# A change to a kernel

A Trainium2 kernel in raw Bass. Each change is traced through the code before it is run; then its result is given, and at the end why.

## The inputs

From the reference program:

~~~python
kernel_name = 'mk_recurrent_d1_jaxref_r4_ec451e'
_drawn_inputs = setup_inputs
def setup_inputs(seed: int=0):
    np.random.seed(seed)
    _w = jnp.asarray
    def _L0_attn_setup():
        import jax, jax.numpy as jnp
        import numpy as np
        B, S, D = (4, 512, 256)
        key = jax.random.key(seed)
        kx, kq, kk, kv = jax.random.split(key, 4)
        bound = float(np.sqrt(6.0 / (D + D)))
        return {'x': jax.random.normal(kx, (B, S, D), dtype=jnp.float32), 'WQ': jax.random.uniform(kq, (D, D), jnp.float32, -bound, bound), 'WK': jax.random.uniform(kk, (D, D), jnp.float32, -bound, bound), 'WV': jax.random.uniform(kv, (D, D), jnp.float32, -bound, bound)}
    _L0_attn_in = _L0_attn_setup()
    def _L0_ffn_setup():
        import jax, jax.numpy as jnp
        import numpy as np
        E = 8
        G = 4
        LG = 2
        TOPK = 2
        ROUTE_SCALE = 1.0
        def _grouped_mm(x, w, counts):
            counts = counts.astype(jnp.int32)
            if hasattr(jax.lax, 'ragged_dot'):
                return jax.lax.ragged_dot(x, w, counts)
            offs = jnp.cumsum(counts)
            eid = jnp.searchsorted(offs, jnp.arange(x.shape[0]), side='right')
            oh = jax.nn.one_hot(eid, w.shape[0], dtype=x.dtype)
            return jnp.einsum('nd,ne,edh->nh', x, oh, w)
        key = jax.random.key(seed)
        ks = jax.random.split(key, 8)
        bs, slen, dim, hid, shid = (2, 512, 256, 128, 256)
        std = 0.02
        return {'x': jax.random.normal(ks[0], (bs, slen, dim), jnp.float32), 'w_gate': jax.random.normal(ks[1], (E, dim), jnp.float32) * std, 'w1': jax.random.normal(ks[2], (E, dim, hid), jnp.float32) * std, 'w2': jax.random.normal(ks[3], (E, hid, dim), jnp.float32) * std, 'w3': jax.random.normal(ks[4], (E, dim, hid), jnp.float32) * std, 'sw1': jax.random.normal(ks[5], (shid, dim), jnp.float32) * std, 'sw2': jax.random.normal(ks[6], (dim, shid), jnp.float32) * std, 'sw3': jax.random.normal(ks[7], (shid, dim), jnp.float32) * std, 'expert_bias': jnp.zeros((E,), jnp.float32)}
    _L0_ffn_in = _L0_ffn_setup()
    _d = {'L0_attn_x': _L0_attn_in['x'], 'L0_attn_WQ': _L0_attn_in['WQ'], 'L0_attn_WK': _L0_attn_in['WK'], 'L0_attn_WV': _L0_attn_in['WV'], 'L0_ffn_w_gate': _L0_ffn_in['w_gate'], 'L0_ffn_w1': _L0_ffn_in['w1'], 'L0_ffn_w2': _L0_ffn_in['w2'], 'L0_ffn_w3': _L0_ffn_in['w3'], 'L0_ffn_sw1': _L0_ffn_in['sw1'], 'L0_ffn_sw2': _L0_ffn_in['sw2'], 'L0_ffn_sw3': _L0_ffn_in['sw3'], 'L0_ffn_expert_bias': _L0_ffn_in['expert_bias']}
    _x0 = _d['L0_attn_x']
    _d['L0_attn_x'] = jax.random.normal(jax.random.fold_in(jax.random.key(seed), 1), (8, 512, 256), dtype=_x0.dtype)
    del _x0
    return _d
def setup_inputs(seed=0):
    import zlib
    import numpy as np
    out = dict(_drawn_inputs(seed))
    spreads = {'L0_ffn_expert_bias': (0.0, 0.8)}
    factors = {'L0_attn_WQ': 8.0,
     'L0_attn_WK': 8.0,
     'L0_attn_WV': 8.0,
     'L0_ffn_w_gate': 8.0,
     'L0_ffn_w1': 8.0,
     'L0_ffn_w2': 8.0,
     'L0_ffn_w3': 8.0,
     'L0_ffn_sw1': 8.0,
     'L0_ffn_sw2': 8.0,
     'L0_ffn_sw3': 8.0}
    for name, (base, spread) in spreads.items():
        noise = np.random.default_rng([zlib.crc32(name.encode()), seed]).standard_normal(out[name].shape)
        drawn = base * np.exp(spread * noise) if base else spread * noise
        out[name] = jnp.asarray(drawn.astype(out[name].dtype))
    for name, factor in factors.items():
        out[name] = (out[name] * factor).astype(out[name].dtype)
    return out
~~~

## The kernel

This version passes the check below. Parts that the changes do not touch are left out, as marked.

~~~python
from contextlib import ExitStack
import concourse.bass as bass
import concourse.mybir as mybir
F32 = mybir.dt.float32
F32R = mybir.dt.float32r
BF16 = mybir.dt.bfloat16
ALU = mybir.AluOpType
ACT = mybir.ActivationFunctionType
AX = mybir.AxisListType
P = 128
EPS = 1e-5
MASKED = -3.0e38
DROPPED = 1.0e38
def build(nc, x, WQ, WK, WV, w_gate, w1, w2, w3, sw1, sw2, sw3, expert_bias, out):
    B, S, D = x.shape
    E, _, H = w1.shape
    T = S // P
    C = D // P
    NT = B * T
    NTOK = B * S
    VG = D + E
    K = 2
    NR = NT * K
    RB = NR // B
    RG = RB // 2
    PAIRS = E * E
    G = 4
    assert S == 512 and D == 256 and H == P and E == 8 and PAIRS == 64 and RG == 4
    with ExitStack() as ctx:
        def sb(name, shape, dt=F32):
            return ctx.enter_context(nc.sbuf_tensor(name, shape, dt))
        def sem(name):
            return ctx.enter_context(nc.semaphore(name))
        bank = [ctx.enter_context(nc.psum_tensor(f"bank{i}", [P, 512], F32)) for i in range(8)]
# ... lines 35 to 38 left out
        ident = sb("ident", [P, P])
        ident_bf = sb("ident_bf", [P, P], BF16)
        causal_bf = sb("causal_bf", [P, P], BF16)
        zero_bf = sb("zero_bf", [P, D], BF16)
        ones_bf = sb("ones_bf", [P, P], BF16)
        before = sb("before", [P, G, G])
# ... lines 45 to 51 left out
        upper = sb("upper", [P, 1])
        pair_of_partition = sb("pair_of_partition", [P, 1])
        bias_bc = sb("bias_bc", [P, E])
        raw_qkv = sb("raw_qkv", [P, 3, C, D])
# ... lines 56 to 75 left out
        XT, VV, QT, PT = 2 * C * S, 2 * 2 * T * VG, 2 * C * S, 2 * 2 * S
# ... lines 77 to 80 left out
        SW, HT, SS, OH, PO = 2 * 3 * C * D, 2 * C * S, 2 * RG * 2 * H, RG * P, 2 * RG * PAIRS
        assert SW + HT + SS + 2 * OH + PO + P <= XT + VV + QT + PT
        part_end = [0]
        def part(n):
            part_end[0] += n
            return arena[:, part_end[0] - n:part_end[0]]
        swT = part(SW).rearrange("p (h w c d) -> p h w c d", h=2, w=3, c=C)
        A_stack = part(P)
        assert part_end[0] <= XT + VV // 2
        hT = part(HT).rearrange("p (h c s) -> p h c s", h=2, c=C)
        silu_split = part(SS).rearrange("p (g r h d) -> p g r h d", g=2, r=RG, h=2)
        one_hot_T = part(2 * OH).rearrange("p (g s) -> p g s", g=2)
        pair_one_hot = part(PO).rearrange("p (g r s) -> p g r s", g=2, r=RG)
        A_T = sb("A_T", [P, P], F32R)
        B_T = sb("B_T", [P, PAIRS])
        xn8 = sb("xn8", [P, C, 8])
        w13_flat = w13[:, :, :, :, :].rearrange("p a e c h -> p (a e c h)")
        h_silu = w13_flat[:, 0:C * S].rearrange("p (c s) -> p c s", c=C)
        h_full = w13_flat[:, C * S:2 * C * S].rearrange("p (c s) -> p c s", c=C)
        gate = w13_flat[:, 2 * C * S:3 * C * S].rearrange("p (t d) -> p t d", t=T)
        row_silu = w13_flat[:, 3 * C * S:4 * C * S].rearrange("p (g r d) -> p g r d", g=2, r=RG)
        w_rows = sb("w_rows", [P, NR])
        pair_rows = sb("pair_rows", [P, NR], BF16)
        gs = sb("gs", [P, NT, G])
        l_max = sb("l_max", [P, NT])
        l_sum = sb("l_sum", [P, NT])
        l_inv = sb("l_inv", [P, NT])
        raw_flat = raw_qkv[:, :, :, :].rearrange("p n c d -> p (n c d)")
        RT = NT * E
        ra, rb, rc, rs = [raw_flat[:, n * RT:(n + 1) * RT].rearrange("p (t e) -> p t e", e=E) for n in range(4)]
        scratch_end = [4 * RT]
        def scratch(n):
            scratch_end[0] += n
            return raw_flat[:, scratch_end[0] - n:scratch_end[0]]
        beats = scratch(T * G * 2 * G).rearrange("p (t g u h) -> p t g u h", t=T, g=G, u=2)
        rank = scratch(T * G).rearrange("p (t g) -> p t g", t=T)
        left = scratch(T * E).rearrange("p (t e) -> p t e", t=T)
        best = scratch(T * E).rearrange("p (t e) -> p t e", t=T)
        picked = scratch(T * K * E).rearrange("p (t k e) -> p t k e", t=T, k=K)
        w_picked = scratch(T * K * E).rearrange("p (t k e) -> p t k e", t=T, k=K)
        largest = scratch(T)
        e_of = sb("e_of", [P, NT, K])
        at_least = sb("at_least", [P, NT, K, E], BF16)
        ends = sb("ends", [P, E])
        at_or_past = raw_flat[:, 0:NR * (E - 1)].rearrange("p (r e) -> p r e", e=E - 1)
        g_of = raw_flat[:, 2 * RT:2 * RT + NR]
        sum_w, pair_out = raw_flat[:, 0:H], raw_flat[:, H:H + PAIRS]
        names = """x0_half0 x0_half1 w_loaded x_loaded out_stored0 out_stored1 last_stored experts_loaded
            const_part const_ready wq_turned wq_ready wk_ready m_summed m_hi_ready m_ready wvg_hi wvg_ready gate_turned
            stats_part stats_done rstd_part rstd_done centered xn0_tiles xn_done x_turned x_hi x_lo
            v_summed v_hi v_lo logits_kept q_summed q_hi q_lo scores_done max_done exp_done
            p_turned pT_hi pT_lo pv_done inv_done attn_kept
            sw_turned sw_hi sw_ready xn8_ready tables_summed b_kept a_split a_turned a_ready
            route logits_max shifted route_exp inv_sum scored counted rows_ready
            h1_done h3_done h_silu_done h_mult_done h_hi h_lo o_done gate_done gated summed0 summed1
            bc_done one_hot_done gathered rows_silu rows_hi rows_lo pair_one_hot_done accumulated0 accumulated1
            inv_part wqk_loaded sum_ready sum_turned pairs_ready last_tile_done last_gate_done last_gated last_added last_summed bias_loaded""".split()
        s = {n: sem(n) for n in names}
        x_v = x.rearrange("b (t p) d -> b p t d", p=P)
        out_v = out.rearrange("b (t p) d -> b p t d", p=P)
        block = ctx.enter_context(nc.Block())
        LOOP1 = B - 2
        LAST_PIECES = (slice(0, 2), slice(2, 3), slice(3, 4))
        WARM_UP = 18
        ROUTE = 20
        ROUTED = 2 + ROUTE * B
        def sequence(i):
            return 0 if i == B - 1 else i + 1
        @block.sync
        def _(sp):
            def load_x(b, slot_b):
                sp.dma_start(x_ring[:, slot_b % 2, :, :], x_v[b, :, :, :]).then_inc(s["x_loaded"], 16)
            for half in range(2):
                t2 = slice(2 * half, 2 * half + 2)
                sp.dma_start(x_ring[:, 0, t2, :], x_v[0, :, t2, :]).then_inc(s[f"x0_half{half}"], 16)
            for n, w in enumerate((WQ, WK)):
                sp.dma_start(raw_qkv[:, n, :, :], w.rearrange("(c p) k -> p c k", p=P)).then_inc(s["wqk_loaded"], 16)
            sp.dma_start(raw_qkv[:, 2, :, :], WV.rearrange("(c p) k -> p c k", p=P)).then_inc(s["w_loaded"], 16)
            sp.dma_start(raw_gate[:, :], w_gate).then_inc(s["w_loaded"], 16)
            sp.dma_start(bias_bc[:, :], expert_bias.unsqueeze(0).to_broadcast([P, E])).then_inc(s["bias_loaded"], 16)
            load_x(1, 1)
            def step(b):
                sp.wait_ge(s["xn_done"], b + 1)
                sp.wait_ge(s["x_loaded"], 16 * b + 16)
                load_x(b + 2, b)
            step(0)
            for n, w in enumerate((sw1, sw3, sw2)):
                sp.dma_start(raw_sw[:, n, :, :], w.rearrange("(c p) k -> p c k", p=P)).then_inc(s["experts_loaded"], 16)
            for n, w in enumerate((w1, w3)):
                sp.dma_start(w13[:, n, :, :, :], w.rearrange("e (c p) h -> p e c h", p=P)).then_inc(s["experts_loaded"], 16)
            sp.dma_start(w2_sb[:, :, :], w2.rearrange("e h d -> h e d")).then_inc(s["experts_loaded"], 16)
            for b in range(1, LOOP1):
                step(b)
            def store(i):
                sp.wait_ge(s[f"summed{i % 2}"], 16 * (i // 2 + 1))
                sp.dma_start(out_v[sequence(i), :, :, :], x_ring[:, i % 2, :, :]).then_inc(s[f"out_stored{i % 2}"], 16)
            for i in range(B - 2):
                store(i)
            sp.wait_ge(s["out_stored1"], 16 * (B // 2 - 1))
            load_x(sequence(B - 1), B - 1)
            store(B - 2)
            for n in (1, 0, 2):
                tiles = LAST_PIECES[n]
                if n == 0:
                    sp.wait_ge(s["last_added"], 1)
                else:
                    sp.wait_ge(s["last_summed"], n)
                sp.dma_start(out_v[0, :, tiles, :], x_ring[:, (B - 1) % 2, tiles, :]).then_inc(s["last_stored"], 16)
            sp.wait_ge(s["out_stored0"], 16 * (B // 2))
            sp.wait_ge(s["last_stored"], 16 * len(LAST_PIECES))
        @block.gpsimd
        def _(pool):
            def made(ins):
                ins.then_inc(s["const_part"], 1)
            made(nc.gpsimd.memset(ident[:, :], 0.0))
            made(nc.gpsimd.memset(causal_bf[:, :], 0.0))
# ... lines 197 to 208 left out
            pool.wait_ge(s["const_part"], 10)
            nc.gpsimd.tensor_copy(ident_bf[:, :], ident[:, :]).then_inc(s["const_ready"], 1)
            def rstd_of(b):
                pool.wait_ge(s["stats_done"], b + 1)
                nc.gpsimd.tensor_tensor(var_eps[:, :], mv[:, :, 1], eps[:, :], ALU.add).then_inc(s["rstd_part"], 1)
                pool.wait_ge(s["rstd_part"], b + 1)
                if b > 0:
                    pool.wait_ge(s["xn_done"], b)
                nc.gpsimd.tensor_tensor(rstd[:, :], var_eps[:, :], neg_half[:, :], ALU.pow).then_inc(s["rstd_done"], 1)
            def normalise(n, half):
                t2 = slice(2 * half, 2 * half + 2)
                if half == 0:
                    pool.wait_ge(s["x_turned"], C * n)
                nc.gpsimd.tensor_tensor(xn[:, t2, :], x_ring[:, n % 2, t2, :], mv[:, t2, 0:1].to_broadcast([P, 2, D]),
                                        ALU.subtract).then_inc(s["centered"], 1)
                pool.wait_ge(s["centered"], 2 * n - 3 + half)
                ins = nc.gpsimd.tensor_tensor(xn[:, t2, :], xn[:, t2, :], rstd[:, t2].unsqueeze(2).to_broadcast([P, 2, D]),
                                              ALU.mult)
                if half == 1:
                    ins.then_inc(s["xn_done"], 1)
            def iota(dst, pattern, base, mult):
                nc.gpsimd.iota(dst, pattern=pattern, base=base, channel_multiplier=mult,
                               allow_small_or_imprecise_dtypes=True).then_inc(s["const_ready"], 1)
            rstd_of(0)
            iota(iota_e[:, :], [[1, E]], 0, 0)
# ... lines 234 to 237 left out
            def keep_logits(b):
                pool.wait_ge(s["v_lo"], T * (b + 1))
                nc.gpsimd.tensor_tensor(logits[:, bass.ds(b * T, T), :], v_ring[:, b % 2, 0, :, D:VG].bitcast(F32),
                                        v_ring[:, b % 2, 1, :, D:VG].bitcast(F32), ALU.add).then_inc(s["logits_kept"], 1)
            def shift_logits(b):
                tiles = bass.ds(b * T, T)
                pool.wait_ge(s["logits_max"], b + 1)
                nc.gpsimd.tensor_tensor(ra[:, tiles, :], logits[:, tiles, :], l_max[:, tiles].unsqueeze(2).to_broadcast([P, T, E]),
                                        ALU.subtract).then_inc(s["shifted"], 1)
            def score(b):
                tiles = bass.ds(b * T, T)
                pool.wait_ge(s["inv_sum"], b + 1)
                nc.gpsimd.tensor_tensor(rc[:, tiles, :], rb[:, tiles, :], l_inv[:, tiles].unsqueeze(2).to_broadcast([P, T, E]),
                                        ALU.mult).then_inc(s["scored"], 1)
                pool.wait_ge(s["scored"], 3 * b + 1)
                nc.gpsimd.tensor_tensor(rs[:, tiles, :], rc[:, tiles, :], bias_bc[:, :].unsqueeze(1).to_broadcast([P, T, E]),
                                        ALU.add).then_inc(s["scored"], 1)
                pool.wait_ge(s["scored"], 3 * b + 2)
                both = rs[:, tiles, :].rearrange("p t (g u) -> p t g u", u=2)
                nc.gpsimd.tensor_tensor(gs[:, tiles, :], both[:, :, :, 0], both[:, :, :, 1], ALU.add).then_inc(s["scored"], 1)
            rstd_of(1)
            keep_logits(0)
            pool.wait_ge(s["bias_loaded"], 16)
            for b in range(0, LOOP1):
                shift_logits(b)
# ... lines 263 to 272 left out
            def add_x(i):
                pool.wait_ge(s["gated"], 2 * (i + 1))
                pool.dma_start(x_ring[:, i % 2, :, :], x_v[sequence(i), :, :, :], accum_op=ALU.add).then_inc(s[f"summed{i % 2}"], 16)
            for i in range(B - 1):
                add_x(i)
            pool.wait_ge(s["x_loaded"], 16 * B)
            pool.wait_ge(s["last_gated"], 1)
            slot = x_ring[:, (B - 1) % 2, LAST_PIECES[0], :]
            nc.gpsimd.tensor_tensor(slot, slot, gate[:, LAST_PIECES[0], :], ALU.add).then_inc(s["last_added"], 1)
        @block.tensor
        def _(pe):
            def mm(dst, lhsT, rhs, start, stop, **kw):
                return nc.tensor.matmul(dst, lhsT, rhs, start=start, stop=stop, skip_group_check=True, **kw)
            def split_products(dst, terms, onto=False):
                last = len(terms) - 1
                for n, (lh, ll, rh, rl) in enumerate(terms):
                    mm(dst, lh, rh, n == 0 and not onto, False)
                    mm(dst, lh, rl, False, False)
                    ins = mm(dst, ll, rh, False, n == last)
                return ins
# ... lines 293 to 295 left out
            pe.wait_ge(s["const_ready"], 1)
            pe.wait_ge(s["wqk_loaded"], 16 * 2)
            for n in range(2):
                for kc in range(C):
# ... lines 300 to 309 left out
            def turn_x0():
                for t in range(T):
                    if t < T - 1:
                        pe.wait_ge(s["xn0_tiles"], t + 1)
                    else:
                        pe.wait_ge(s["xn_done"], 1)
                    for c in range(C):
                        ins = nc.tensor.transpose(x_bank[c][:, t * P:(t + 1) * P], xn[:, t, c * P:(c + 1) * P], ident[:, :])
                        if t == T - 1:
                            ins.then_inc(s["x_turned"], 1)
            def turn_x(b, c):
                pe.wait_ge(s["xn_done"], b + 1)
                if b > 0:
                    pe.wait_ge(s["q_lo"], C * b)
                for t in range(T):
                    ins = nc.tensor.transpose(x_bank[c][:, t * P:(t + 1) * P], xn[:, t, c * P:(c + 1) * P], ident[:, :])
                ins.then_inc(s["x_turned"], 1)
            def values(b, t):
                tok = slice(t * P, (t + 1) * P)
                dst = v_bank
                if b == 0:
                    dst = first_v_banks[t]
                else:
                    pe.wait_ge(s["v_lo"], T * b + t)
                if t == 0:
                    pe.wait_ge(s["x_lo"], C * (b + 1))
                split_products(dst[:, 0:VG], [(xT_hi_all[:, b, c, tok], xT_lo_all[:, b, c, tok], WVG_hi[:, c, :], WVG_lo[:, c, :])
                                              for c in range(C)]).then_inc(s["v_summed"], 1)
            def queries(b, ec):
                pe.wait_ge(s["x_lo"], C * (b + 1))
                e = slice(ec * P, (ec + 1) * P)
                split_products(x_bank[ec][:, :], [(M_hi[:, c, e], M_lo[:, c, e], xT_hi_all[:, b, c, :], xT_lo_all[:, b, c, :])
                                                  for c in range(C)]).then_inc(s["q_summed"], 1)
            def scores(b, i):
                if i == 0:
                    pe.wait_ge(s["q_lo"], C * (b + 1))
                if i >= 2 or b > 0:
                    pe.wait_ge(s["exp_done"], T * b + i - 1)
                n = (i + 1) * P
                tok = slice(i * P, n)
                dst = sc_bank[i % 2][:, 0:n]
                split_products(dst, [(qT[:, 0, c, tok], qT[:, 1, c, tok], xT_hi_all[:, b, c, 0:n], xT_lo_all[:, b, c, 0:n])
                                     for c in range(C)])
                mm(sc_bank[i % 2][:, i * P:n], ident_bf[:, :], causal_bf[:, :], False, True).then_inc(s["scores_done"], 1)
            def turn_probs(b, i):
                pe.wait_ge(s["exp_done"], T * b + i + 1)
                if i >= 2 or b > 0:
                    pe.wait_ge(s["pT_lo"], T * b + i - 1)
                for j in range(i + 1):
                    ins = nc.tensor.transpose(pt_bank[i % 2][:, j * P:(j + 1) * P], probs[:, i % 2, j * P:(j + 1) * P], ident[:, :])
                ins.then_inc(s["p_turned"], 1)
            def weigh(b, i):
                pe.wait_ge(s["pT_lo"], T * b + i + 1)
                if i > 0 or b > 0:
                    pe.wait_ge(s["attn_kept"], T * b + i)
                split_products(pv_bank[:, 0:D], [(pT[:, i % 2, 0, j * P:(j + 1) * P], pT[:, i % 2, 1, j * P:(j + 1) * P],
                                                  v_ring[:, b % 2, 0, j, 0:D], v_ring[:, b % 2, 1, j, 0:D])
                                                 for j in range(i + 1)]).then_inc(s["pv_done"], 1)
# ... lines 368 to 411 left out
            def turn_sw(n):
                if n == 0:
                    pe.wait_ge(s["experts_loaded"], 16 * 6)
                pe.wait_ge(*((s["q_lo"], C * B) if n < 2 else (s["v_lo"], T * B)))
                for kc in range(C):
                    for dc in range(C):
                        ins = nc.tensor.transpose(sw_bank[n][:, kc * D + dc * P:kc * D + (dc + 1) * P],
                                                  raw_sw[:, n, dc, kc * P:(kc + 1) * P], ident[:, :])
                ins.then_inc(s["sw_turned"], 1)
            table_bank = [x_bank[0], x_bank[1]]
            def table(n, quarter):
                pe.wait_ge(s["xn8_ready"], 1)
                pe.wait_ge(s["sw_ready"], 1 + n)
                for g in range(quarter * E // 4, (quarter + 1) * E // 4):
                    for c in range(C):
                        ins = mm(table_bank[n][:, g * 8:(g + 1) * 8], w13[:, n, g, c, :], xn8[:, c, :],
                                 c == 0, c == C - 1)
                ins.then_inc(s["tables_summed"], 1)
# ... lines 430 to 447 left out
            weigh(b, 3)
            h1_bank, h3_bank, o_bank, bc_bank, g_bank, acc_bank = bank[0:2], bank[2:4], bank[4], bank[5], bank[6], bank[7]
            def hidden(i, hc, w, dst, done):
                b = sequence(i)
                if i > 0:
                    pe.wait_ge(s["h_mult_done"], C * i + hc - (C - 1))
                hid = slice(hc * P, (hc + 1) * P)
                split_products(dst[hc][:, :], [(swT[:, 0, w, c, hid], swT[:, 1, w, c, hid], xT_hi_all[:, b, c, :], xT_lo_all[:, b, c, :])
                                               for c in range(C)]).then_inc(s[done], 1)
            def routed_out():
                mm(o_bank[:, 0:D], zero_bf[:, 0:P], zero_bf[:, :], True, False)
                pe.wait_ge(s["pairs_ready"], 1)
                for g in range(E):
                    mm(o_bank[0:8, 0:D], pair_out[:, g * 8:(g + 1) * 8], w2_sb[:, g, :], False, False)
            def out_tile(t, dst, onto=False):
                tok = slice(t * P, (t + 1) * P)
                return split_products(dst, [(hT[:, 0, c, tok], hT[:, 1, c, tok], swT[:, 0, 2, c, :], swT[:, 1, 2, c, :])
                                            for c in range(C)], onto=onto)
            def shared_out(i, half):
                if half == 0:
                    pe.wait_ge(s["h_lo"], C * (i + 1))
                if half == 1 or 0 < i < B - 1:
                    pe.wait_ge(s["gate_done"], 2 * i + half)
                for u in range(2):
                    ins = out_tile(2 * half + u, o_bank[:, u * D:(u + 1) * D], onto=i == B - 1 and u == 0)
                ins.then_inc(s["o_done"], 1)
            def spread_pairs(i, g):
                if g == 1 or i > 0:
                    pe.wait_ge(s["one_hot_done"], 2 * i + g)
                for j in range(RG):
                    r = g * RG + j
                    ins = mm(bc_bank[:, j * P:(j + 1) * P], pair_rows[:, bass.ds(i * RB + r, 1)].to_broadcast([P, P]), ident_bf[:, :], True, True)
                ins.then_inc(s["bc_done"], 1)
            def gather(i, g):
                pe.wait_ge(s["one_hot_done"], 2 * i + g + 1)
                if g == 1 or i > 0:
                    pe.wait_ge(s["rows_silu"], RB * i + RG * g)
                for j in range(RG):
                    ins = mm(g_bank[:, j * H:(j + 1) * H], one_hot_T[:, g, j * P:(j + 1) * P], A_stack, True, True)
                ins.then_inc(s["gathered"], 1)
            def accumulate(i, g):
                pe.wait_ge(s["rows_lo"], 2 * i + g + 1)
                pe.wait_ge(s["pair_one_hot_done"], 2 * i + g + 1)
                for j in range(RG):
                    ins = mm(acc_bank[0:PAIRS, 0:2 * H], pair_one_hot[:, g, j, :],
                             silu_split[:, g, j, :, :].rearrange("p h d -> p (h d)"), False, True)
                ins.then_inc(s[f"accumulated{g}"], 1)
            pe.wait_ge(s["a_split"], 2)
            nc.tensor.transpose(x_bank[0][:, 0:P], A_T[:, :].bitcast(F32), ident[:, :]).then_inc(s["a_turned"], 1)
            table(1, 0)
            pe.wait_ge(s["sw_ready"], 3)
            pe.wait_ge(s["exp_done"], T * B)
            hidden(0, 0, 0, h1_bank, "h1_done")
            table(1, 1)
            pe.wait_ge(s["route"], ROUTED)
            for n in range(4):
                ins = mm(bc_bank[:, 0:P], ones_bf[:, :], at_least[:, :, :, :].rearrange("p t k e -> p (t k e)")[:, n * P:(n + 1) * P],
                         n == 0, n == 3)
            ins.then_inc(s["counted"], 1)
            pe.wait_ge(s["pT_lo"], T * B)
            hidden(0, 0, 1, h3_bank, "h3_done")
            table(1, 2)
            pe.wait_ge(s["rows_ready"], 1)
            spread_pairs(0, 0)
            hidden(0, 1, 0, h1_bank, "h1_done")
            pe.wait_ge(s["a_ready"], 1)
            gather(0, 0)
            spread_pairs(0, 1)
            table(1, 3)
            hidden(0, 1, 1, h3_bank, "h3_done")
            gather(0, 1)
            pe.wait_ge(s["attn_kept"], T * B)
            pe.wait_ge(s["b_kept"], 1)
            mm(acc_bank[0:PAIRS, 0:2 * H], zero_bf[:, 0:PAIRS], zero_bf[:, 0:2 * H], True, True)
            def step2(i):
                hidden(i, 0, 0, h1_bank, "h1_done")
                hidden(i, 0, 1, h3_bank, "h3_done")
                spread_pairs(i, 0)
                shared_out(i - 1, 0)
                accumulate(i - 1, 0)
                gather(i, 0)
                spread_pairs(i, 1)
                hidden(i, 1, 0, h1_bank, "h1_done")
                shared_out(i - 1, 1)
                gather(i, 1)
                hidden(i, 1, 1, h3_bank, "h3_done")
                accumulate(i - 1, 1)
            for i in range(1, B - 1):
                step2(i)
            i = B - 1
            spread_pairs(i, 0)
            accumulate(i - 1, 0)
            hidden(i, 0, 0, h1_bank, "h1_done")
            hidden(i, 0, 1, h3_bank, "h3_done")
            gather(i, 0)
            spread_pairs(i, 1)
            shared_out(i - 1, 0)
            accumulate(i - 1, 1)
            gather(i, 1)
            hidden(i, 1, 0, h1_bank, "h1_done")
            hidden(i, 1, 1, h3_bank, "h3_done")
            accumulate(i, 0)
            shared_out(i - 1, 1)
            accumulate(i, 1)
            pe.wait_ge(s["sum_ready"], 1)
            nc.tensor.transpose(bc_bank[:, 0:PAIRS], sum_w[0:PAIRS, :], ident[0:PAIRS, 0:PAIRS]).then_inc(s["sum_turned"], 1)
            pe.wait_ge(s["gate_done"], 2 * i)
            routed_out()
            shared_out(i, 0)
            pe.wait_ge(s["rows_silu"], RB * B)
            for t, dst in ((2, g_bank), (3, bc_bank)):
                out_tile(t, dst[:, 0:D]).then_inc(s["last_tile_done"], 1)
        @block.scalar
        def _(act):
            sc_bank, pt_bank, pv_bank, v_bank, x_bank = bank[0:2], bank[2:4], bank[4], bank[5], bank[6:8]
            first_v_banks = [bank[5], bank[4], bank[2], bank[3]]
            def copy(dst, src, scale=1.0):
                return nc.scalar.activation(dst, src, ACT.Copy, scale=scale)
            def x_high(b, c):
                act.wait_ge(s["x_turned"], C * b + c + 1)
                copy(xT_hi_all[:, b, c, :], x_bank[c][:, :]).then_inc(s["x_hi"], 1)
            def v_high(b, t):
                src = first_v_banks[t] if b == 0 else v_bank
                act.wait_ge(s["v_summed"], T * b + t + 1)
                copy(v_ring[:, b % 2, 0, t, :], src[:, 0:VG]).then_inc(s["v_hi"], 1)
            def q_high(b, c):
                act.wait_ge(s["q_summed"], C * b + c + 1)
                if c == 0 and (b > 0):
                    act.wait_ge(s["scores_done"], T * b)
                copy(qT[:, 0, c, :], x_bank[c][:, :]).then_inc(s["q_hi"], 1)
            def soft(b, i):
                act.wait_ge(s["max_done"], T * b + i + 1)
                if i >= 2 or b > 0:
                    act.wait_ge(s["p_turned"], T * b + i - 1)
                if b > 0:
                    act.wait_ge(s["inv_done"], T * b + i + 1 - T)
                n = (i + 1) * P
                nc.scalar.activation(probs[:, i % 2, 0:n], sc_bank[i % 2][:, 0:n], ACT.Exp, bias=neg_max[:, i:i + 1],
                                     accum_out=row_sum[:, i:i + 1]).then_inc(s["exp_done"], 1)
            def p_high(b, i):
                act.wait_ge(s["p_turned"], T * b + i + 1)
                if i >= 2 or b > 0:
                    act.wait_ge(s["pv_done"], T * b + i - 1)
                n = (i + 1) * P
                copy(pT[:, i % 2, 0, 0:n], pt_bank[i % 2][:, 0:n]).then_inc(s["pT_hi"], 1)
            def keep_attn(b, i):
                act.wait_ge(s["pv_done"], T * b + i + 1)
                act.wait_ge(s["inv_done"], T * b + i + 1)
                copy(attn_all[:, b * T + i, :], pv_bank[:, 0:D], scale=row_inv[:, i:i + 1]).then_inc(s["attn_kept"], 1)
            def exp_logits(b):
                tiles = bass.ds(b * T, T)
                act.wait_ge(s["shifted"], b + 1)
                nc.scalar.activation(rb[:, tiles, :], ra[:, tiles, :], ACT.Exp).then_inc(s["route_exp"], 1)
            act.wait_ge(s["w_loaded"], 16 * 2)
            copy(WVG_hi[:, :, 0:D], raw_qkv[:, 2, :, :]).then_inc(s["wvg_hi"], 1)
            act.wait_ge(s["wq_turned"], 1)
            copy(probs[:, 0, :], bank[0][:, :]).then_inc(s["wq_ready"], 1)
            act.wait_ge(s["wq_turned"], 2)
            copy(probs[:, 1, :], bank[1][:, :]).then_inc(s["wk_ready"], 1)
            act.wait_ge(s["gate_turned"], 1)
            copy(WVG_hi[:, :, D:VG], bank[2][:, 0:C * E].rearrange("p (c e) -> p c e", c=C)).then_inc(s["wvg_hi"], 1)
            x_high(0, 0)
            x_high(0, 1)
            act.wait_ge(s["m_summed"], 1)
            copy(M_hi[:, :, :].rearrange("p c d -> p (c d)"), bank[3][:, :], scale=D ** -0.5).then_inc(s["m_hi_ready"], 1)
            v_high(0, 0)
            v_high(0, 1)
# ... lines 615 to 647 left out
            def sw_high(n):
                act.wait_ge(s["sw_turned"], n + 1)
                copy(swT[:, 0, n, :, :].rearrange("p c d -> p (c d)"), sw_bank[n][:, :]).then_inc(s["sw_hi"], 1)
            soft(b, 0)
            soft(b, 1)
# ... lines 653 to 665 left out
            act.wait_ge(s["tables_summed"], 4)
            copy(A_T[:, 0:PAIRS], x_bank[0][:, 0:PAIRS]).then_inc(s["a_split"], 1)
            keep_attn(b, 3)
            act.wait_ge(s["a_turned"], 1)
            copy(A_stack, x_bank[0][:, 0:P]).then_inc(s["a_ready"], 1)
            h1_bank, h3_bank, o_bank, bc_bank, g_bank, acc_bank = bank[0:2], bank[2:4], bank[4], bank[5], bank[6], bank[7]
            def silu_hidden(i, hc):
                act.wait_ge(s["h1_done"], C * i + hc + 1)
                if i > 0:
                    act.wait_ge(s["h_mult_done"], C * i + hc - (C - 1))
                nc.scalar.activation(h_silu[:, hc, :], h1_bank[hc][:, :], ACT.Silu).then_inc(s["h_silu_done"], 1)
            def h_high(i, hc):
                act.wait_ge(s["h_mult_done"], C * i + hc + 1)
                if i > 0:
                    act.wait_ge(s["o_done"], 2 * i)
                copy(hT[:, 0, hc, :], h_full[:, hc, :]).then_inc(s["h_hi"], 1)
            def silu_rows(i, g):
                act.wait_ge(s["route"], ROUTED)
                act.wait_ge(s["gathered"], 2 * i + g + 1)
                if i > 0:
                    act.wait_ge(s["rows_lo"], 2 * i + g - 1)
                for j in range(RG):
                    r = g * RG + j
                    nc.scalar.activation(row_silu[:, g, j, :], g_bank[:, j * H:(j + 1) * H], ACT.Silu,
                                         scale=w_rows[:, bass.ds(i * RB + r, 1)]).then_inc(s["rows_silu"], 1)
            def rows_high(i, g):
                act.wait_ge(s["rows_silu"], RB * i + RG * (g + 1))
                if i > 0:
                    act.wait_ge(s[f"accumulated{g}"], i)
                for j in range(RG):
                    weight = w_rows[:, :].rearrange("p (t k) -> p t k", k=K)[:, bass.ds(i * T + (g * RG + j) // K, 1), j % K]
                    ins = copy(silu_split[:, g, j, 0, :], row_silu[:, g, j, :], scale=weight)
                ins.then_inc(s["rows_hi"], 1)
            def silu_out(i, half):
                act.wait_ge(s["o_done"], 2 * i + half + 1)
                if isinstance(i, int) and i < 2:
                    act.wait_ge(s["xn_done"], B - 1 + i)
                elif i < B - 1:
                    act.wait_ge(s[f"out_stored{i % 2}"], 16 * (i // 2))
                to = gate if i == B - 1 else x_ring[:, i % 2, :, :]
                nc.scalar.activation(to[:, 2 * half:2 * half + 2, :].rearrange("p t d -> p (t d)"), o_bank[:, :],
                                     ACT.Silu).then_inc(s["gate_done"], 1)
            silu_hidden(0, 0)
            h_high(0, 0)
            silu_rows(0, 0)
            silu_hidden(0, 1)
            rows_high(0, 0)
            silu_rows(0, 1)
            h_high(0, 1)
            rows_high(0, 1)
            def step2(i):
                silu_hidden(i, 0)
                silu_out(i - 1, 0)
                silu_rows(i, 0)
                rows_high(i, 0)
                silu_hidden(i, 1)
                silu_rows(i, 1)
                silu_out(i - 1, 1)
                h_high(i, 0)
                h_high(i, 1)
                rows_high(i, 1)
            for i in range(1, B - 1):
# ... lines 728 to 739 left out
            silu_out(i, 0)
            for t, src in ((2, g_bank), (3, bc_bank)):
                act.wait_ge(s["last_tile_done"], t - 1)
                nc.scalar.activation(gate[:, t, :], src[:, 0:D], ACT.Silu).then_inc(s["last_gate_done"], 1)
        @block.vector
        def _(dve):
            sc_bank, pt_bank, pv_bank, v_bank, x_bank = bank[0:2], bank[2:4], bank[4], bank[5], bank[6:8]
            first_v_banks = [bank[5], bank[4], bank[2], bank[3]]
            def low(dst, src, high):
                return nc.vector.tensor_tensor(dst, src, high.bitcast(F32), ALU.subtract)
            def stats(b, t):
                if b == 0:
                    dve.wait_ge(s[f"x0_half{t // 2}"], 16)
                elif t == 0:
                    dve.wait_ge(s["x_loaded"], 16 * (b + 1) - 16)
                if t == T - 1 and (b > 2):
                    dve.wait_ge(s["centered"], 2 * b - 4)
                ins = nc.vector.bn_stats(bn[:, t, :], x_ring[:, b % 2, t, :])
                if t == T - 1:
                    ins.then_inc(s["stats_part"], 1)
            def mean_var(b):
                dve.wait_ge(s["const_ready"], 1)
                dve.wait_ge(s["stats_part"], b + 1)
                if b > 0:
                    dve.wait_ge(s["rstd_part"], b)
                for t in range(T):
                    ins = nc.vector.bn_aggr(mv[:, t, :], bn[:, t, :])
                ins.then_inc(s["stats_done"], 1)
            def scale_x(b, t):
                if t == 0:
                    dve.wait_ge(s["rstd_done"], b + 1)
                    if b > 0:
                        dve.wait_ge(s["x_turned"], C * b)
                ins = nc.vector.tensor_scalar(xn[:, t, :], x_ring[:, b, t, :], mv[:, t, 0:1], rstd[:, t:t + 1],
                                              ALU.subtract, ALU.mult)
                if t == T - 1:
                    ins.then_inc(s["xn_done"], 1)
                elif b == 0:
                    ins.then_inc(s["xn0_tiles"], 1)
            def x_low(b, c):
                dve.wait_ge(s["x_hi"], C * b + c + 1)
                low(xT_lo_all[:, b, c, :], x_bank[c][:, :], xT_hi_all[:, b, c, :]).then_inc(s["x_lo"], 1)
            def v_low(b, t):
                src = first_v_banks[t] if b == 0 else v_bank
                dve.wait_ge(s["v_hi"], T * b + t + 1)
                low(v_ring[:, b % 2, 1, t, :], src[:, 0:VG], v_ring[:, b % 2, 0, t, :]).then_inc(s["v_lo"], 1)
            def q_low(b, c):
                dve.wait_ge(s["q_hi"], C * b + c + 1)
                low(qT[:, 1, c, :], x_bank[c][:, :], qT[:, 0, c, :]).then_inc(s["q_lo"], 1)
            def row_max(b, i):
                dve.wait_ge(s["scores_done"], T * b + i + 1)
                nc.vector.tensor_reduce(neg_max[:, i:i + 1], sc_bank[i % 2][:, 0:(i + 1) * P], AX.X, ALU.max,
                                        negate=True).then_inc(s["max_done"], 1)
            def p_low(b, i):
                dve.wait_ge(s["pT_hi"], T * b + i + 1)
                n = (i + 1) * P
                low(pT[:, i % 2, 1, 0:n], pt_bank[i % 2][:, 0:n], pT[:, i % 2, 0, 0:n]).then_inc(s["pT_lo"], 1)
            def invert(b, i):
                dve.wait_ge(s["exp_done"], T * b + i + 1)
                if b > 0:
                    dve.wait_ge(s["attn_kept"], T * b + i + 1 - T)
                nc.vector.reciprocal(row_inv[:, i:i + 1], row_sum[:, i:i + 1]).then_inc(s["inv_done"], 1)
            def logits_max(b):
                dve.wait_ge(s["logits_kept"], b + 1)
                tiles = bass.ds(b * T, T)
                nc.vector.tensor_reduce(l_max[:, tiles], logits[:, tiles, :], AX.X, ALU.max).then_inc(s["logits_max"], 1)
            def logits_sum(b):
                dve.wait_ge(s["route_exp"], b + 1)
                tiles = bass.ds(b * T, T)
                nc.vector.tensor_reduce(l_sum[:, tiles], rb[:, tiles, :], AX.X, ALU.add).then_inc(s["inv_part"], 1)
            def logits_inv(b):
                dve.wait_ge(s["inv_part"], b + 1)
                tiles = bass.ds(b * T, T)
                nc.vector.reciprocal(l_inv[:, tiles], l_sum[:, tiles]).then_inc(s["inv_sum"], 1)
# ... lines 814 to 868 left out
            dve.wait_ge(s["route"], 1)
            nc.vector.tensor_tensor(pair_of_partition[:, :], partition[:, :], upper[:, :], ALU.add).then_inc(s["route"], 1)
            x_low(0, 0)
            x_low(0, 1)
# ... lines 873 to 890 left out
            v_low(0, 3)
            def step(b, norm=True):
                p = b + 1
                n = b + 2
                routes = b > 0
                def also(*steps):
                    if routes:
                        for k in steps:
                            route(b - 1, k)
# ... lines 900 to 956 left out
            def sw_low(n):
                dve.wait_ge(s["sw_hi"], n + 1)
                low(swT[:, 1, n, :, :].rearrange("p c d -> p (c d)"), sw_bank[n][:, :],
                    swT[:, 0, n, :, :].rearrange("p c d -> p (c d)")).then_inc(s["sw_ready"], 1)
            def also(*steps):
                for k in steps:
                    route(b - 1, k)
# ... lines 964 to 1008 left out
            dve.wait_ge(s["route"], ROUTED + 1)
            nc.vector.tensor_tensor(at_or_past, row_id[:, :, :].rearrange("p t k -> p (t k)").unsqueeze(2).to_broadcast([P, NR, E - 1]),
                                    ends[:, 0:E - 1].unsqueeze(1).to_broadcast([P, NR, E - 1]), ALU.is_ge).then_inc(s["route"], 1)
            dve.wait_ge(s["route"], ROUTED + 2)
            nc.vector.tensor_reduce(g_of, at_or_past, AX.X, ALU.add).then_inc(s["route"], 1)
            dve.wait_ge(s["route"], ROUTED + 3)
            nc.vector.scalar_tensor_tensor(out=pair_rows[:, :], in0=g_of, scalar=float(E),
                                           in1=e_of[:, :, :].rearrange("p t k -> p (t k)"),
                                           op0=ALU.mult, op1=ALU.add).then_inc(s["rows_ready"], 1)
            h1_bank, h3_bank, o_bank, bc_bank, g_bank, acc_bank = bank[0:2], bank[2:4], bank[4], bank[5], bank[6], bank[7]
            def pair_one_hots(i, g):
                if i > 0:
                    dve.wait_ge(s[f"accumulated{g}"], i)
                elif g == 0:
                    dve.wait_ge(s["rows_ready"], 1)
                nc.vector.tensor_tensor(pair_one_hot[:, g, :, :], iota_pair[:, :].unsqueeze(1).to_broadcast([P, RG, PAIRS]),
                                        pair_rows[:, bass.ds(i * RB + g * RG, RG)].unsqueeze(2).to_broadcast([P, RG, PAIRS]),
                                        ALU.is_equal).then_inc(s["pair_one_hot_done"], 1)
            def one_hot(i, g):
                dve.wait_ge(s["bc_done"], 2 * i + g + 1)
                if i > 0:
                    dve.wait_ge(s["gathered"], 2 * i + g - 1)
                nc.vector.tensor_scalar(one_hot_T[:, g, :], bc_bank[:, :], pair_of_partition[:, 0:1], None,
                                        ALU.is_equal).then_inc(s["one_hot_done"], 1)
            def h_mult(i, hc):
                dve.wait_ge(s["h_silu_done"], C * i + hc + 1)
                dve.wait_ge(s["h3_done"], C * i + hc + 1)
                if i > 0:
                    dve.wait_ge(s["h_lo"], C * i + hc + 1 - C)
                nc.vector.tensor_tensor(h_full[:, hc, :], h3_bank[hc][:, :], h_silu[:, hc, :], ALU.mult).then_inc(s["h_mult_done"], 1)
            def h_low(i, hc):
                dve.wait_ge(s["h_hi"], C * i + hc + 1)
                low(hT[:, 1, hc, :], h_full[:, hc, :], hT[:, 0, hc, :]).then_inc(s["h_lo"], 1)
            def rows_low(i, g):
                dve.wait_ge(s["rows_hi"], 2 * i + g + 1)
                for j in range(RG):
                    ins = nc.vector.scalar_tensor_tensor(out=silu_split[:, g, j, 1, :], in0=row_silu[:, g, j, :],
                                                         scalar=w_rows[:, bass.ds(i * RB + g * RG + j, 1)],
                                                         in1=silu_split[:, g, j, 0, :].bitcast(F32),
                                                         op0=ALU.mult, op1=ALU.subtract)
                ins.then_inc(s["rows_lo"], 1)
            def gate_attn(i, half):
                dve.wait_ge(s["gate_done"], 2 * i + half + 1)
                b = sequence(i)
                g2 = x_ring[:, i % 2, 2 * half:2 * half + 2, :]
                return nc.vector.tensor_tensor(g2, g2, attn_all[:, bass.ds(b * T + 2 * half, 2), :], ALU.mult)
            pair_one_hots(0, 0)
            h_mult(0, 0)
# ... lines 1057 to 1065 left out
            def step2(i):
                one_hot(i, 0)
                rows_low(i - 1, 1)
                gate_attn(i - 1, 0).then_inc(s["gated"], 1)
                one_hot(i, 1)
                h_mult(i, 0)
                pair_one_hots(i, 0)
                rows_low(i, 0)
                h_mult(i, 1)
                gate_attn(i - 1, 1).then_inc(s["gated"], 1)
                h_low(i, 0)
                pair_one_hots(i, 1)
                h_low(i, 1)
# ... lines 1079 to 1092 left out
            dve.wait_ge(s["accumulated1"], B)
            nc.vector.tensor_reduce(sum_w[0:PAIRS, :], acc_bank[0:PAIRS, 0:2 * H].rearrange("p (h d) -> p d h", h=2),
                                    AX.X, ALU.add).then_inc(s["sum_ready"], 1)
            dve.wait_ge(s["sum_turned"], 1)
            nc.vector.tensor_tensor(pair_out, bc_bank[:, 0:PAIRS], B_T[:, :], ALU.mult).then_inc(s["pairs_ready"], 1)
            gate_attn(i - 1, 1).then_inc(s["gated"], 1)
            h_low(i, 0)
            h_low(i, 1)
            dve.wait_ge(s["x_loaded"], 16 * B)
            def times_attn(n):
                tiles = LAST_PIECES[n]
                if n == 0:
                    dve.wait_ge(s["gate_done"], 2 * i + 1)
                else:
                    dve.wait_ge(s["last_gate_done"], n)
                nc.vector.tensor_tensor(gate[:, tiles, :], gate[:, tiles, :], attn_all[:, tiles, :], ALU.mult).then_inc(s["last_gated"], 1)
            def plus_x(n):
                tiles = LAST_PIECES[n]
                slot = x_ring[:, i % 2, tiles, :]
                dve.wait_ge(s["last_gated"], n + 1)
                nc.vector.tensor_tensor(slot, slot, gate[:, tiles, :], ALU.add).then_inc(s["last_summed"], 1)
            times_attn(0)
            times_attn(1)
# ... lines 1116 to 1118 left out
NAMES = ["L0_attn_x", "L0_attn_WQ", "L0_attn_WK", "L0_attn_WV", "L0_ffn_w_gate", "L0_ffn_w1", "L0_ffn_w2", "L0_ffn_w3",
         "L0_ffn_sw1", "L0_ffn_sw2", "L0_ffn_sw3", "L0_ffn_expert_bias"]
def kernel(**inputs):
# ... lines 1122 to 1126 left out
    for name in NAMES:
        a = np.ascontiguousarray(inputs[name])
        arrays[f"in_{name}"] = a
        args.append(nc.dram_tensor(f"in_{name}", a.shape, mybir.dt.from_np(a.dtype), kind="ExternalInput").ap())
    out = nc.dram_tensor("out", inputs["L0_attn_x"].shape, F32, kind="ExternalOutput").ap()
# ... lines 1132 to 1135 left out
~~~

## The check

Each version is built for the chip and then run in the instruction-level simulator with its race detector on. The run must end, and the outputs must be finite and agree with the reference within bounds. A version can fail by a data race, a semaphore race, a deadlock, NaN or inf, wrong values, a read of memory that it has not written, or a refusal by the build. The simulator fills memory that was never written with NaN and refuses most reads of bytes that still belong to an earlier tile. The race detector takes semaphore waits and drains, with what follows from them, as order. Queue order serves between TensorE's matmuls and transposes, except in the row-tile case below; on another engine it does not order a compute instruction's write after an earlier compute instruction's read, whatever the distance. It also counts as data races, when nothing orders them, two engines on one PSUM bank and 32-partition quadrant, reads included; two matmuls from different row tiles of one tiling mode into one bank and quadrant; and two Pool instructions in which different Q7 cores both read or both write the same 16 partitions, the cores being counted from each operand's start partition. A wait on an engine's compute instruction covers its earlier compute instructions. Most reads of SBUF or PSUM bytes last written under another tensor's name are refused, padding included.

## Change 1, to the kernel above

~~~diff
--- before.py
+++ after.py
@@ -101,6 +101,9 @@
         row_silu = w13_flat[:, 3 * C * S:4 * C * S].rearrange("p (g r d) -> p g r d", g=2, r=RG)
         w_rows = sb("w_rows", [P, NR])
         pair_rows = sb("pair_rows", [P, NR], BF16)
+        pair_T = sb("pair_T", [NR, P], BF16)
+        spread = sb("spread", [P, 2, RG * P], BF16)
+        pairs_dram = nc.dram_tensor("pairs", [NR, P], BF16).ap()
         gs = sb("gs", [P, NT, G])
         l_max = sb("l_max", [P, NT])
         l_sum = sb("l_sum", [P, NT])
@@ -134,7 +137,7 @@
             route logits_max shifted route_exp inv_sum scored counted rows_ready
             h1_done h3_done h_silu_done h_mult_done h_hi h_lo o_done gate_done gated summed0 summed1
             bc_done one_hot_done gathered rows_silu rows_hi rows_lo pair_one_hot_done accumulated0 accumulated1
-            inv_part wqk_loaded sum_ready sum_turned pairs_ready last_tile_done last_gate_done last_gated last_added last_summed bias_loaded""".split()
+            inv_part wqk_loaded sum_ready sum_turned pairs_ready last_tile_done last_gate_done last_gated last_added pairs_turned pairs_kept pairs_out spread0 spread1 last_summed bias_loaded""".split()
         s = {n: sem(n) for n in names}
         x_v = x.rearrange("b (t p) d -> b p t d", p=P)
         out_v = out.rearrange("b (t p) d -> b p t d", p=P)
@@ -174,7 +177,20 @@
             def store(i):
                 sp.wait_ge(s[f"summed{i % 2}"], 16 * (i // 2 + 1))
                 sp.dma_start(out_v[sequence(i), :, :, :], x_ring[:, i % 2, :, :]).then_inc(s[f"out_stored{i % 2}"], 16)
+            def load_pairs(i):
+                for g in range(2):
+                    if i > 1:
+                        sp.wait_ge(s["one_hot_done"], 2 * (i - 1) + g + 1)
+                    rows = pairs_dram[i * RB + g * RG:i * RB + (g + 1) * RG, :].rearrange("r p -> (r p)")
+                    sp.dma_start(spread[:, g, :], rows.unsqueeze(0).to_broadcast([P, RG * P])).then_inc(s[f"spread{g}"], 16)
+            sp.wait_ge(s["pairs_kept"], 1)
+            sp.dma_start(pairs_dram, pair_T[:, :]).then_inc(s["pairs_out"], 16)
+            sp.wait_ge(s["pairs_out"], 16)
+            load_pairs(1)
+            load_pairs(2)
             for i in range(B - 2):
+                if i + 3 < B:
+                    load_pairs(i + 3)
                 store(i)
             sp.wait_ge(s["out_stored1"], 16 * (B // 2 - 1))
             load_x(sequence(B - 1), B - 1)
@@ -471,12 +487,14 @@
                 for u in range(2):
                     ins = out_tile(2 * half + u, o_bank[:, u * D:(u + 1) * D], onto=i == B - 1 and u == 0)
                 ins.then_inc(s["o_done"], 1)
-            def spread_pairs(i, g):
-                if g == 1 or i > 0:
-                    pe.wait_ge(s["one_hot_done"], 2 * i + g)
+            def turn_pairs():
+                mm(acc_bank[0:NR, 3 * P:4 * P], pair_rows[:, :], ident_bf[:, :], True, True).then_inc(s["pairs_turned"], 1)
+            def spread_pairs(g):
+                if g == 1:
+                    pe.wait_ge(s["one_hot_done"], g)
                 for j in range(RG):
                     r = g * RG + j
-                    ins = mm(bc_bank[:, j * P:(j + 1) * P], pair_rows[:, bass.ds(i * RB + r, 1)].to_broadcast([P, P]), ident_bf[:, :], True, True)
+                    ins = mm(bc_bank[:, j * P:(j + 1) * P], pair_rows[:, r:r + 1].to_broadcast([P, P]), ident_bf[:, :], True, True)
                 ins.then_inc(s["bc_done"], 1)
             def gather(i, g):
                 pe.wait_ge(s["one_hot_done"], 2 * i + g + 1)
@@ -508,11 +526,12 @@
             hidden(0, 0, 1, h3_bank, "h3_done")
             table(1, 2)
             pe.wait_ge(s["rows_ready"], 1)
-            spread_pairs(0, 0)
+            turn_pairs()
+            spread_pairs(0)
             hidden(0, 1, 0, h1_bank, "h1_done")
             pe.wait_ge(s["a_ready"], 1)
             gather(0, 0)
-            spread_pairs(0, 1)
+            spread_pairs(1)
             table(1, 3)
             hidden(0, 1, 1, h3_bank, "h3_done")
             gather(0, 1)
@@ -522,11 +541,9 @@
             def step2(i):
                 hidden(i, 0, 0, h1_bank, "h1_done")
                 hidden(i, 0, 1, h3_bank, "h3_done")
-                spread_pairs(i, 0)
                 shared_out(i - 1, 0)
                 accumulate(i - 1, 0)
                 gather(i, 0)
-                spread_pairs(i, 1)
                 hidden(i, 1, 0, h1_bank, "h1_done")
                 shared_out(i - 1, 1)
                 gather(i, 1)
@@ -535,12 +552,10 @@
             for i in range(1, B - 1):
                 step2(i)
             i = B - 1
-            spread_pairs(i, 0)
             accumulate(i - 1, 0)
             hidden(i, 0, 0, h1_bank, "h1_done")
             hidden(i, 0, 1, h3_bank, "h3_done")
             gather(i, 0)
-            spread_pairs(i, 1)
             shared_out(i - 1, 0)
             accumulate(i - 1, 1)
             gather(i, 1)
@@ -706,6 +721,8 @@
                 nc.scalar.activation(to[:, 2 * half:2 * half + 2, :].rearrange("p t d -> p (t d)"), o_bank[:, :],
                                      ACT.Silu).then_inc(s["gate_done"], 1)
             silu_hidden(0, 0)
+            act.wait_ge(s["pairs_turned"], 1)
+            copy(pair_T[:, :], acc_bank[0:NR, 3 * P:4 * P]).then_inc(s["pairs_kept"], 1)
             h_high(0, 0)
             silu_rows(0, 0)
             silu_hidden(0, 1)
@@ -1025,10 +1042,13 @@
                                         pair_rows[:, bass.ds(i * RB + g * RG, RG)].unsqueeze(2).to_broadcast([P, RG, PAIRS]),
                                         ALU.is_equal).then_inc(s["pair_one_hot_done"], 1)
             def one_hot(i, g):
-                dve.wait_ge(s["bc_done"], 2 * i + g + 1)
                 if i > 0:
+                    dve.wait_ge(s[f"spread{g}"], 16 * i)
                     dve.wait_ge(s["gathered"], 2 * i + g - 1)
-                nc.vector.tensor_scalar(one_hot_T[:, g, :], bc_bank[:, :], pair_of_partition[:, 0:1], None,
+                else:
+                    dve.wait_ge(s["bc_done"], g + 1)
+                ids = bc_bank[:, :] if i == 0 else spread[:, g, :]
+                nc.vector.tensor_scalar(one_hot_T[:, g, :], ids, pair_of_partition[:, 0:1], None,
                                         ALU.is_equal).then_inc(s["one_hot_done"], 1)
             def h_mult(i, hc):
                 dve.wait_ge(s["h_silu_done"], C * i + hc + 1)
~~~

### Trace

1. Inventory, in diff order.
 - New SBUF `pair_T` [64,128] bf16 and `spread` [128,2,512] bf16, and a DRAM tensor `pairs` [64,128] bf16.
 - New semaphores `pairs_turned`, `pairs_kept`, `pairs_out`, `spread0`, `spread1`.
 - SP: store `pair_T` to DRAM, then broadcast loads `load_pairs(1..7)` interleaved with `store`.
 - PE: new `turn_pairs` into `acc_bank[0:64, 384:512]`; `spread_pairs` reduced to i = 0.
 - PE sequence: `turn_pairs()` goes between `table(1, 2)` and `spread_pairs(0)`; the spreads leave `step2` and the last iteration.
 - ACT: a copy of `acc_bank` into `pair_T` after `silu_hidden(0, 0)`.
 - DVE: `one_hot` reads `spread` for i > 0 and `bc_bank` for i = 0.

2. Sizes. NT = 32, NR = 64, RB = 8, RG = 4. `pair_T` adds 256 bytes per partition and `spread` 2048. The whole allocation is partly left out, so no total can be formed; the growth is small.

3. Is the transposed data right? The matmul gives `out[r, p] = sum_k pair_rows[k, r] * ident[k, p] = pair_rows[p, r]`, shape [64,128], within one bank. The old spread put `pair_rows[p, r]` in column p for every partition. A flattened load of rows i*8+g*4 to i*8+g*4+3 puts the same values in columns j*128+p. For i = 1, g = 0 that is rows 8 to 11; for i = 7, g = 1 it is rows 60 to 63. Pair numbers stay below 64, exact in bf16. Values agree.

4. Operand legality. Both matmul operands are bf16 SBUF and the output is fp32 PSUM. ACT reads PSUM and writes bf16 SBUF. The DMAs are bf16 to bf16 on SP, with no cast. The load repeats its source, not its destination; the Trainium skill's DMA page permits a repeated source. `tensor_scalar` takes bf16 SBUF data with an fp32 pointer scalar. No operand is refused on these facts.

5. DRAM ordering. `sp.wait_ge(s["pairs_kept"], 1)` precedes the store, and `sp.wait_ge(s["pairs_out"], 16)` precedes `load_pairs(1)`. The full increment of 16 means the data landed, so the read follows the write.

6. Can `spread` be overwritten before it is read? `load_pairs(2)` waits for `one_hot_done` at 2*1+g+1: 3 for g = 0 and 4 for g = 1, exactly `one_hot(1, g)`. `load_pairs(7)` waits for 13 and 14, which are `one_hot(6, g)`. Each half has its own semaphore, and its next load is issued only after the reader of the previous one. `one_hot(i, g)` waits for 16*i, one load per i from 1. The counts match and two loads never share a semaphore in flight.

7. Can SP deadlock? In the loop at i = 0, `load_pairs(3)` waits for `one_hot(2, 1)` before `store(0)`. On DVE that follows `gate_attn(1, 0)`, which needs `silu_out(1, 0)`; its wait is on `xn_done`, not a store. At i = 1, `load_pairs(4)` needs `one_hot(3, 1)`, after `gate_attn(2, 0)`, thus `silu_out(2, 0)`, which waits for `out_stored0` at 16; `store(0)` is already issued. At i = 4, `load_pairs(7)` needs `one_hot(6, 1)`, then `gate_attn(5, 0)` and `silu_out(5)`, which waits for `out_stored1` at 32: `store(1)` and `store(3)`, both issued. At i = 5 no load remains. No cycle appears.

8. Removed spreads. They waited for `one_hot_done` at 2*i+g; `gather(i, g)` still waits for 2*i+g+1, so its operand is covered. `bc_bank` now sees no write after i = 0 until the `sum_w` transpose, which follows `sum_ready`, well after both early one-hots. This closes.

9. Which bank is `acc_bank`? It is `bank[7]`. The tables use `table_bank = [x_bank[0], x_bank[1]]` with `x_bank` = `bank[6:8]`, so `table(1, q)` writes bank 7, columns g*8, on all 128 partitions. Does the new start flag harm the tables? `table(1, 2)` has closed its groups before `turn_pairs`, and each group of `table(1, 3)` starts with its own `c == 0`. Clearing bits leaves data in place, so columns 0:48 keep their sums and columns 384:512 are disjoint from 0:64. The values are safe.

10. Is the ACT read of bank 7 kept apart from `table(1, 3)`? PE order after `turn_pairs()` is `spread_pairs(0)`, `hidden(0, 1, 0)`, wait `a_ready`, `gather(0, 0)`, `spread_pairs(1)`, `table(1, 3)`. The reader is `copy(pair_T[:, :], acc_bank[0:NR, 3 * P:4 * P])`, on quadrants 0 and 1 of bank 7. The table matmuls write all four quadrants. The Trainium skill's PSUM page counts a TensorE write and a ScalarE read on one bank and quadrant as a collision even at disjoint columns.
 The PE waits in between are `a_ready`, raised by ACT before `silu_hidden(0, 0)` and so before the copy; `one_hot_done` at 1; and `xn8_ready` and `sw_ready` at 2, which belong to setup. PE never waits for `pairs_kept`; only SP does.

11. Could `one_hot_done` at 1 carry the order? `one_hot(0, 0)` waits for `bc_done` at 1, a PE increment. Ahead of it on DVE stand `pair_one_hots(0, 0)` and `h_mult(0, 0)`; the latter waits for `h_silu_done` at 1, which is `silu_hidden(0, 0)`, the ACT instruction just before the copy. A wait covers earlier instructions, not the following one. Only an `h_low(0, 0)` ahead of `one_hot(0, 0)`, through `h_high(0, 0)`, would cover the copy. DVE lines 1057 to 1065 are left out, so that position is not printed. `step2` shows `one_hot` ahead of `h_low`, and neither printed body of `one_hot` supplies the link.

12. Later users of bank 7. The zeroing matmul follows `gather(0, 1)`, which waits for `rows_silu` at 4; `silu_rows(0, 0)` is after the copy on ACT, so that write is ordered. It comes too late for `table(1, 3)`. The read behind `b_kept` is in left-out lines; a DVE read of bank 7 after `tables_summed` could also meet the ACT copy unordered.

13. Weighing. Data, counts, DRAM order and SP progress all close. The shared bank does not: ACT reads bank 7, quadrants 0 and 1, while `table(1, 3)` may write it, and no printed wait orders them. The expected first failure is a PSUM bank conflict between that copy and `table(1, 3)`. The remaining doubt is the left-out DVE order at i = 0.

Verdict before the run: it fails with a data race (chance of passing: 21 in 100).

### Result

The version failed with a data race.

~~~text
PsumBankConflict: PSUM bank conflict (core 0): PE WRITE(bank7) and the earlier Activation READ(bank7) both use PSUM bank 7, partitions 0-31, and nothing orders them: the earlier instruction is Activation instruction #180 and engine PE is only synchronized with Activation instructions through #179.
Prior Instruction I-2740 : ACT Activation wait:S[pairs_turned]>=1 out=[dt.bfloat16@pair_T_set:[[128, 64], [1, 128]]] in=[dt.float32@bank7_set+384:[[512, 64], [1, 128]], 0, 1, 0] func=ActivationFunctionType.Copy  update:S[pairs_kept]++1
Current Instruction I-1630 :  PE Matmult wait:S[sw_ready]>=2 out=[dt.float32@bank7_set+48:[[512, 128], [1, 8]]] in=[dt.float32@xn8_set:[[16, 128], [1, 8]], dt.float32@w13_set+3584:[[4096, 128], [1, 128]]] start_tensor_calc=True stop_tensor_calc=False tile_size=(128, 128) tile_position=(0, 0) 
~~~

## Trying a fix

Step 10 found this fault: Activation #180 is the `pair_T` copy reading `bank7_set+384`, and the PE write at `bank7_set+48`, columns 48:56, opens `table(1, 3)`. PE is synchronized only through #179, so it needs `pairs_kept` at 1 there.

~~~diff
--- before.py
+++ after.py
@@ -533,4 +533,5 @@
             gather(0, 0)
             spread_pairs(1)
+            pe.wait_ge(s["pairs_kept"], 1)
             table(1, 3)
             hidden(0, 1, 1, h3_bank, "h3_done")
~~~

The copy itself raises `pairs_kept`, so its read ends before `table(1, 3)` writes bank 7. The copy needs only `pairs_turned` and earlier ACT work, all fed by PE instructions ahead of the wait, so no cycle arises. The count is one increment with two waits at 1. A DVE read behind the last table is likely ordered through `tables_summed`. The remaining risk is a hidden second fault in the `spread` loads or left-out lines. Chance of passing: 86 in 100.

The patched version passed the check.

The pass confirms that the missing order was between the copy and `table(1, 3)`; the patched version was not run on a chip. The wait cures the fault and keeps the whole change. It gives up the overlap of the copy with `table(1, 3)` and the PE work behind it. The same wait directly after `turn_pairs()` would also order them, but would hold back more PE work. That a DVE read follows through `tables_summed` is a guess at left-out lines.

## Why change 1 failed

The rule is on the Trainium skill's PSUM page and in the check: two engines may not use one bank and 32-partition quadrant together, reads included, even at disjoint columns. Before the change no printed ACT instruction read bank 7 in this stretch, so PE needed no wait there. On a chip an overlap in time raises `PSUM_COLLISION` and can give the reader wrong data, here pair numbers; whether the timing overlaps is not run.

The trace in hindsight. Step 10 decided it, and step 11's narrower point, that a wait covers earlier instructions and not the following one, matches the message. The message also settles the doubt about the left-out DVE order at i = 0: no `h_low(0, 0)` link reached PE before the table write. Step 12's possible DVE overlap behind `b_kept` rests on left-out lines. The patched version passed, but in it a DVE read that waits for `table(1, 3)` through `tables_summed` also follows the copy, so that pass does not tell whether the failing version had this second conflict. Step 2 formed no total; the patched version fits, as it passed the build.

To carry over. When a change parks a temporary in unused columns of a PSUM bank, check that the next access by another engine to any column of that bank and quadrant is ordered after the evacuating copy. A wait on the copy, or on a later compute instruction of its engine, gives that order; a wait on the instruction before it does not.
